# A change to a kernel

A Trainium2 kernel in Tile. Each change is traced through the code before it is run; then its result is given, and at the end why.

## The inputs

From the reference program:

~~~python
kernel_name = 'mk_decoder_postln_d2_seqx_r4_b2f78e'
~~~

The reference program's inputs, by name, type and shape:

~~~text
x: float32 [4, 1024, 256]
ctx_1024: float32 [4, 154, 256]
mask_BxS2_bk0: bool [4, 154]
L0_attn_w_in: float32 [768, 256]
L0_attn_b_in: float32 [768]
L0_attn_w_out: float32 [256, 256]
L0_attn_b_out: float32 [256]
L0_xattn_Wq: float32 [1024, 256]
L0_xattn_bq: float32 [1024]
L0_xattn_Wk: float32 [1024, 256]
L0_xattn_bk: float32 [1024]
L0_xattn_Wv: float32 [1024, 256]
L0_xattn_bv: float32 [1024]
L0_xattn_Wo: float32 [256, 1024]
L0_xattn_bo: float32 [256]
L0_ffn_w1: float32 [1024, 256]
L0_ffn_conv_w: float32 [1024, 1, 3]
L0_ffn_conv_b: float32 [1024]
L0_ffn_w2: float32 [256, 1024]
L1_attn_W_query: float32 [256, 256]
L1_attn_W_key: float32 [256, 256]
L1_attn_W_value: float32 [256, 256]
L1_xattn_Wq: float32 [256, 256]
L1_xattn_bq: float32 [256]
L1_xattn_Wkv: float32 [256, 512]
L1_xattn_bkv: float32 [512]
L1_xattn_Wo: float32 [256, 256]
L1_xattn_bo: float32 [256]
L1_ffn_W_r: float32 [256, 256]
L1_ffn_W_k: float32 [256, 256]
L1_ffn_W_v: float32 [256, 256]
L1_ffn_mu_r: float32 [256]
L1_ffn_mu_k: float32 [256]
~~~

## The kernel

This version passes the check below. Parts that the changes do not touch are left out, as marked.

~~~python
from contextlib import ExitStack
import concourse.bass as bass
import concourse.tile as tile
from concourse import mybir
from concourse.masks import make_causal_mask, make_identity
from concourse._compat import with_exitstack
F32 = mybir.dt.float32
BF16 = mybir.dt.bfloat16
U8 = mybir.dt.uint8
AF = mybir.ActivationFunctionType
ALU = mybir.AluOpType
AX = mybir.AxisListType
PSUM = bass.MemoryType.PSUM
P = 128
NB = 4
S = 1024
E = 256
LK = 154
NC = S // P
# ... lines 20 to 22 left out
RND = 12582912.0
@with_exitstack
def decoder_kernel(ctx: ExitStack, tc: tile.TileContext, a: dict, out: bass.AP):
    nc = tc.nc
    ctx.enter_context(nc.allow_non_contiguous_dma(reason="small strided parameter loads"))
    const = ctx.enter_context(tc.tile_pool(name="const", bufs=1))
    xpool = ctx.enter_context(tc.tile_pool(name="x", bufs=1))
    small = ctx.enter_context(tc.tile_pool(name="small", bufs=6))
# ... lines 31 to 35 left out
    def load(src, shape, tag, dtype=F32, pool=None):
        t = (pool or wpool).tile(shape, dtype, tag=tag, name=tag)
        nc.sync.dma_start(out=t, in_=src)
        return t
# ... lines 40 to 46 left out
        return load(src.partition_broadcast(P), [P, src.shape[0]], tag, pool=pool)
    xs = []
# ... lines 49 to 54 left out
        xs.append(xpool.tile([P, NC, E], F32, tag=f"x{b}", name=f"x{b}"))
# ... lines 56 to 72 left out
    ident = const.tile([P, P], F32, tag="ident", name="ident")
    make_identity(nc, ident)
    ident_bf = const.tile([P, P], BF16, tag="ident_bf", name="ident_bf")
# ... lines 76 to 89 left out
    def layernorm(b, dst=None, c0=0, n=NC, scalar=False):
        xb = xs[b][:, c0 : c0 + n, :]
# ... lines 92 to 113 left out
    def self_attention(wk, pss, psa):
        def pe(ins):
            tc.keep_in_program_order(ins)
        def mm(o, l, r, start, stop):
            pe(nc.tensor.matmul(o, l, r, start=start, stop=stop))
        def bank():
            return pss.tile([P, 512], F32, tag="s", name="s")
# ... lines 121 to 139 left out
        vts, nmps, nmts = [], [], []
# ... lines 141 to 155 left out
        events = []
        def at(when, f, *args):
            events.append((when, len(events), f, args))
        xTs, ons, sts, qss, pts, accs, ots = {}, {}, {}, {}, {}, {}, {}
        def x_transposed(b, e, q):
            if (e, q) == (0, 0):
                xTs[b] = wk.tile([P, 2, S], F32, tag="xT", name="xT", bufs=1)
            t = bank()
            for j in range(4):
                pe(nc.tensor.transpose(
                    t[:, j * P : (j + 1) * P], xs[b][:, 4 * q + j, e * P : (e + 1) * P], ident
                ))
            (nc.vector.tensor_copy, nc.scalar.copy)[e](xTs[b][:, e, q * 512 : (q + 1) * 512], t)
# ... lines 169 to 278 left out
        def b_unit(s, i, pair):
# ... lines 280 to 282 left out
            rows = [slice(64 * pair + 32 * g, 64 * pair + 32 * g + 32) for g in range(2)]
# ... lines 284 to 315 left out
        def weighted(s, i):
            b, t4 = divmod(s, 4)
            qh, pieces = b_sets[i]
            first, last = i in (0, 3), i in (2, 9)
# ... lines 320 to 333 left out
            if last:
                if qh == 0:
                    ots[s] = wk.tile([P, S], F32, tag="ot", name="ot")
                nc.scalar.copy(ots[s][:, qh * 512 : (qh + 1) * 512], acc)
        def normalised(s, i):
            b, t4 = divmod(s, 4)
            if t4 == 0 and i == 0:
                ons[b] = wk.tile([P, NC, E], F32, tag="on", name="on", bufs=1)
            ot = ots[s]
            c0 = 4 * i
            on = ons[b][:, :, t4 * 64 : (t4 + 1) * 64].rearrange("p c (g d) -> p c g d", g=4)
# ... lines 345 to 349 left out
            rs = small.tile([P, 4, 4], F32, tag="rs8", name="rs8", bufs=2)
# ... lines 351 to 357 left out
        def turned_back(b, e, q):
            if (e, q) == (0, 0):
                ots[b, "n"] = wk.tile([P, 2, S], F32, tag="onT", name="onT", bufs=1)
            t = bank()
            for j in range(4):
                pe(nc.tensor.transpose(
                    t[:, j * P : (j + 1) * P], ons[b][:, 4 * q + j, e * P : (e + 1) * P], ident
                ))
            nc.scalar.copy(ots[b, "n"][:, e, q * 512 : (q + 1) * 512], t)
        def out_projected(b, i):
            onT = ots[b, "n"]
            t = bank()
            for j in range(2):
                c = 2 * i + j
                for e in range(2):
                    mm(
                        t[:, j * E : (j + 1) * E],
                        onT[:, e, c * P : (c + 1) * P],
                        l0a_wo[:, e, :],
# ... lines 377 to 383 stand in the diff
            xb = xs[b][:, 2 * i : 2 * i + 2, :]
            nc.vector.scalar_tensor_tensor(xb, y, 0.0, xb, ALU.max, ALU.add)
            nc.vector.scalar_tensor_tensor(xb, y, 0.0, xb, ALU.min, ALU.add)
            if i % 2:
                layernorm(b, None, 2 * i - 2, 4)
        T = 20
        for b in range(NB):
            t0 = 4 * b * T
            for i in range(4):
                q, e = divmod(i, 2)
                if b:
                    at(t0 - 2 * T + (3.5, 7.5, 9.5, 11.5)[i], x_transposed, b, e, q)
                else:
                    at(-60 + i + q, x_transposed, b, e, q)
                at(t0 + (i // 2 - 1) * T + (3.5, 7.5)[i % 2], values, b, i)
                at(t0 + 5 * T + 3.5 + 4 * i, turned_back, b, e, q)
                at(t0 + (i // 2 + 7) * T + (11.5, 15.5)[i % 2] if b < 3 else t0 + 6 * T + i, out_projected, b, i)
        for i in range(2 * NB):
# ... lines 402 to 422 left out
        for s in range(4 * NB + 1):
# ... lines 424 to 430 left out
            if s > 0:
                at(s * T + 19, together, *[(b_unit, s - 1, 9, pair) for pair in range(2)])
        for _, _, f, args in sorted(events, key=lambda e: e[:2]):
            f(*args)
    with (
        tc.tile_pool(name="l0a", bufs=2, reuse_waits="tile") as wk,
        tc.tile_pool(name="ps_l0a", bufs=7, space=PSUM, reuse_waits="tile") as pss,
        tc.tile_pool(name="ps_l0o", bufs=1, space=PSUM, reuse_waits="tile") as psa,
    ):
        self_attention(wk, pss, psa)
    first_weights.close()
    more_weights = ExitStack()
    xwpool = more_weights.enter_context(tc.tile_pool(name="xw2", bufs=1, reuse_waits="tile"))
    l0x_wo = load_kxn("L0_xattn_wo", "xw3", xwpool)
    quantised = {}
    for name, c in (("L0_ffn_w1", 2), ("L0_ffn_w2", 8)):
        quantised[name] = (
# ... lines 448 to 485 stand in the diff
            nc.vector.tensor_reduce(asum, w, AX.X, ALU.add, apply_absolute_value=True)
            t = bank()
            pe(nc.tensor.matmul(t[:, 0:1], ones, asum, start=True, stop=True))
            wq, mean = quantised[name]
            nc.vector.tensor_scalar(mean, t[:, 0:1], 1.0 / (P * 2048), 1e-5, ALU.mult, ALU.max)
            sc = small.tile([P, 1], F32, tag="wsc", name="wsc")
            nc.vector.reciprocal(sc, mean)
            nc.vector.tensor_scalar(w, w, sc, RND, ALU.mult, ALU.add)
            nc.vector.tensor_scalar(w, w, RND, 1.0, ALU.subtract, ALU.min)
# ... lines 495 to 501 stand in the diff
                    t[:, j * P : (j + 1) * P], xs[b][:, 4 * q + j, e * P : (e + 1) * P], ident
                ))
            (nc.vector.tensor_copy, nc.scalar.copy)[e](xTs[b][:, e, q * 512 : (q + 1) * 512], t)
# ... lines 505 to 512 stand in the diff
                o = t[:, j // 2, (j % 2) * 256 : (j % 2) * 256 + LK]
# ... lines 514 to 531 stand in the diff
            for e in range(2):
                for g in range(4):
                    mm(
                        t[KR * g : KR * g + LR, :256].rearrange("p (t d) -> p t d", d=64),
                        ctxT[:, b, e, P:], wv[:, e, g], e == 0, e == 1,
                    )
# ... lines 538 to 544 stand in the diff
            b, qh, t4 = s // 8, s // 4 % 2, s % 4
            if i == 0:
                qts[s] = wk.tile([P, 2, 512], F32, tag="qt", name="qt")
            t = bank()
            t8 = 2 * t4 + i
            for e in range(2):
                mm(t, l0x_wq[:, e, t8 * P : (t8 + 1) * P], xTs[b][:, e, qh * 512 : qh * 512 + 512], e == 0, e == 1)
            nc.vector.tensor_scalar(qts[s][:, i, :], t, l0x_bq[:, t8 : t8 + 1], 0.125, ALU.add, ALU.mult)
        def scores(s, j):
            b, t4 = s // 8, s % 4
            t = slot().rearrange("p g (i n) -> p g i n", i=2)[:, :, :, :LK]
# ... lines 556 to 562 stand in the diff
            nc.vector.tensor_reduce(nmx.rearrange("p i g -> p g i"), t, AX.X, ALU.max, negate=True)
            u = wk.tile([P, 4, LK], F32, tag="u", name="u", bufs=3)
            for i in range(2):
                for g in range(2):
                    nc.scalar.activation(
                        u[:, 2 * i + g, :], t[:, g, i, :], AF.Exp,
                        bias=nmx[:, i, g : g + 1], accum_out=ssum[:, i, g : g + 1],
                    )
            nc.vector.reciprocal(rs, ssum)
            p = ps[(4 * s + j) % 5]
            rs = rs.rearrange("p i g -> p (i g)")
            for h in range(4):
                nc.gpsimd.tensor_scalar(
                    p[:, h * P : (h + 1) * P], u[:, h, :P], rs[:, h : h + 1], 1.0, ALU.mult, ALU.mult
                )
            nc.gpsimd.tensor_tensor(
                p[:, 4 * P :].rearrange("p (h n) -> p h n", h=4)[:, :, :LR],
                u[:, :, P:],
                rs.unsqueeze(2).to_broadcast([P, 4, LR]),
                ALU.mult,
            )
        def turned(s, j):
            if j == 0:
                pts[s] = wk.tile([P, 4, 512], F32, tag="pt", name="pt")
                prs[s] = wk.tile([P, 512], F32, tag="pr", name="pr")
            p = ps[(4 * s + j) % 5]
            t = bank()
            for h in range(4):
                pe(nc.tensor.transpose(t[:, h * P : (h + 1) * P], p[:, h * P : (h + 1) * P], ident))
            nc.vector.tensor_copy(pts[s][:, :, j * P : (j + 1) * P], t.rearrange("p (h n) -> p h n", h=4))
            t = bank()
            pe(nc.tensor.transpose(t[:, :P], p[:, 4 * P :], ident))
            nc.scalar.copy(prs[s][:, j * P : (j + 1) * P], t[:, :P])
        def weighted(s, i):
            b, t4 = s // 8, s % 4
# ... lines 598 to 607 stand in the diff
            c = 4 * qh + k
            for t8 in range(8):
                ot = ots[8 * b + 4 * qh + t8 // 2, t8 % 2]
                mm(t[:, :E], ot[:, k * P : (k + 1) * P], l0x_wo[:, t8, :], t8 == 0, t8 == 7)
# ... lines 612 to 656 stand in the diff
    l1x_w = load_kxn("L1_xattn_wqkv", "qkv")
    l1x_bq = load(a["L1_xattn_bq"], [P, 2], "bq")
    l1x_bk = load(a["L1_xattn_bk"], [P, 4], "bk")
    l1x_bv = load(a["L1_xattn_bv"], [P, 2], "bv")
    l1x_wo = load_kxn("L1_xattn_wo", "wo")
    l1x_bo = load_bcast("L1_xattn_bo", "bo")
    wr = load_kxn("L1_ffn_W_r", "fw1")
# ... lines 664 to 909 stand in the diff
        def mm(o, l, r, start, stop):
            pe(nc.tensor.matmul(o, l, r, start=start, stop=stop))
        def bank():
            return pss.tile([P, 512], F32, tag="s", name="s")
        LR = LK - P
        KR = 32
        bq4 = wk.tile([P, 2], F32, tag="bq4", name="bq4", bufs=1)
        nc.vector.tensor_scalar(bq4, l1x_bq, 0.25, None, ALU.mult)
# ... lines 918 to 921 left out
        nc.vector.tensor_reduce(
            row16, ident.rearrange("p (g r) -> p g r", g=4)[:, :, 16], AX.X, ALU.add
# ... lines 924 to 930 left out
        vts, vrs, krs, nmts = [], [], [], []
        for i in range(2):
# ... lines 933 to 936 left out
            vr = wk.tile([P, 4, P], F32, tag=f"vr{i}", name=f"vr{i}", bufs=1)
# ... lines 938 to 952 left out
        events = []
        def at(when, f, *args):
            events.append((when, len(events), f, args))
        xTs, bos, mfs, ons, kts, sts, qss, pts, ots = {}, {}, {}, {}, {}, {}, {}, {}, {}
# ... lines 957 to 969 left out
        def x_transposed(b, e, q):
            if (e, q) == (0, 0):
                xTs[b] = wk.tile([P, 2, S], F32, tag="xT", name="xT", bufs=1)
            t = bank()
            for j in range(4):
                pe(nc.tensor.transpose(
                    t[:, j * P : (j + 1) * P], xs[b][:, 4 * q + j, e * P : (e + 1) * P], ident
                ))
            (nc.vector.tensor_copy, nc.scalar.copy)[e](xTs[b][:, e, q * 512 : (q + 1) * 512], t)
        def keys(b, i):
            if i == 0:
                kts[b] = wk.tile([P, 4, LK], F32, tag="kt", name="kt")
            kt = kts[b]
            t = bank()
            for j in range(2):
                t4 = 2 * i + j
# ... lines 986 to 997 left out
            for g in range(4):
                rows = slice(32 * g, 32 * g + 32)
                nc.gpsimd.tensor_copy(krs[b % 2][rows, tiles, KR * g : KR * g + LR], kt[rows, tiles, P:])
        def values(b):
            t = bank()
            wv = l1x_w[:, :, 768 : 768 + E]
            for e in range(2):
                mm(t[:, :E], ctxT[:, b, e, :P], wv[:, e, :], e == 0, e == 1)
            nc.scalar.copy(vts[b % 2][:, :, 0:16], t[:, :E].rearrange("p (h d) -> p h d", h=H))
# ... lines 1007 to 1024 left out
        def queries(i, q):
            b, h = divmod(i, 2)
            if q == 0:
                sts[i] = wk.tile([P, S], F32, tag="sq", name="sq", bufs=1)
            t = bank()
            cols = slice(q * 512, (q + 1) * 512)
            for e in range(2):
                mm(t, l1x_w[:, e, h * P : (h + 1) * P], xTs[b][:, e, cols], e == 0, e == 1)
            nc.scalar.activation(sts[i][:, cols], t, AF.Identity, bias=bq4[:, h : h + 1], scale=0.25)
# ... lines 1034 to 1079 left out
            p = pts[s, qh, 4] = wk.tile([P, 512], F32, tag="pr", name="pr", bufs=3)
            nc.scalar.activation(p, t, AF.Exp)
        def weighted(s, qh):
            b, t4 = divmod(s, 4)
            acc = psa.tile([P, 512], F32, tag="o", name="acc")
            for g in range(4):
                mm(
                    acc[32 * g : 32 * g + 32, :], vts[b % 2][:, 4 * t4 + g, :], pts.pop((s, qh, g)),
                    True, False,
                )
            mm(acc, vrs[b % 2][:, t4, :], pts.pop((s, qh, 4)), False, True)
            if qh == 0:
                ots[s] = wk.tile([P, S], F32, tag="ot", name="ot")
            nc.scalar.copy(ots[s][:, qh * 512 : (qh + 1) * 512], acc)
# ... lines 1094 to 1096 left out
                ons[b] = wk.tile([P, NC, E], F32, tag="on", name="on", bufs=1)
# ... lines 1098 to 1112 left out
        def turned(b, e, q):
            if (e, q) == (0, 0):
                ots[b, "n"] = wk.tile([P, 2, S], F32, tag="xT", name="onT", bufs=1)
            t = bank()
            for j in range(4):
                pe(nc.tensor.transpose(
                    t[:, j * P : (j + 1) * P], ons[b][:, 4 * q + j, e * P : (e + 1) * P], ident
                ))
            nc.scalar.copy(ots[b, "n"][:, e, q * 512 : (q + 1) * 512], t)
# ... lines 1122 to 1187 left out
        T = 20
# ... lines 1189 to 1228 left out
        for _, _, f, args in sorted(events, key=lambda e: e[:2]):
            f(*args)
    with (
        tc.tile_pool(name="l1x", bufs=2, reuse_waits="tile") as wk,
        tc.tile_pool(name="ps_l1x", bufs=7, space=PSUM, reuse_waits="tile") as pss,
        tc.tile_pool(name="ps_l1y", bufs=1, space=PSUM, reuse_waits="tile") as psa,
# ... lines 1235 to 1249 left out
    w, bias = i["L0_attn_w_in"].T, i["L0_attn_b_in"]
    o["L0_attn_wqkv"] = w
    for n, key in enumerate(("bq", "bk")):
# ... lines 1253 to 1256 left out
    for key in ("q", "k", "v", "o"):
# ... lines 1258 to 1263 left out
    for key in ("query", "key"):
# ... lines 1265 to 1274 left out
    for key in ("W_r", "W_k", "W_v"):
# ... lines 1276 to 1278 left out
    for key in (
        "L0_attn_bq", "L0_attn_bk", "L0_attn_bv", "L0_xattn_bq", "L0_xattn_bk", "L0_xattn_bv", "L1_xattn_bq", "L1_xattn_bk", "L1_xattn_bv",
    ):
# ... lines 1282 to 1287 left out
    arrays, args = {}, {}
    for name, v in _laid_out(inputs).items():
        arrays[f"in_{name}_dram"] = v
        args[name] = nc.dram_tensor(
            f"in_{name}_dram", v.shape, mybir.dt.from_np(v.dtype), kind="ExternalInput"
        ).ap()
# ... lines 1294 to 1298 left out
~~~

## The check

Each version is built for the chip and then run in the instruction-level simulator with its race detector on. The run must end, and the outputs must be finite and agree with the reference within bounds. A version can fail by a data race, a semaphore race, a deadlock, NaN or inf, wrong values, a read of memory that it has not written, or a refusal by the build. The simulator fills memory that was never written with NaN and refuses most reads of bytes that still belong to an earlier tile. Tile gives a tile its slot at its first write; tiles of one tag take their slots in the order in which the code first writes them, while other ready work may be reordered; a deadlock over slots is found when the kernel is built. The race detector takes semaphore waits and drains, with what follows from them, as order. Queue order serves between TensorE's matmuls and transposes, except in the row-tile case below; on another engine it does not order a compute instruction's write after an earlier compute instruction's read, whatever the distance. It also counts as data races, when nothing orders them, two engines on one PSUM bank and 32-partition quadrant, reads included; two matmuls from different row tiles of one tiling mode into one bank and quadrant; and two Pool instructions in which different Q7 cores both read or both write the same 16 partitions, the cores being counted from each operand's start partition. A wait on an engine's compute instruction covers its earlier compute instructions. Most reads of SBUF or PSUM bytes last written under another tensor's name are refused, padding included.

## Change 1, to the kernel above

~~~diff
--- before.py
+++ after.py
@@ -377,7 +377,7 @@
                         e == 0,
                         e == 1,
                     )
-            y = wk.tile([P, 2, E], F32, tag="y0", name="y0", bufs=1)
+            y = wk.tile([P, 2, 512], F32, tag="p", name="y0", bufs=6)[:, :, :E]
             nc.vector.tensor_tensor(
                 y, t.rearrange("p (c n) -> p c n", c=2), bo2.unsqueeze(1).to_broadcast([P, 2, E]), ALU.add
             )
@@ -448,38 +448,43 @@
             fpool.tile([P, c, 2048 // c], BF16, tag=name, name=name),
             fpool.tile([P, 1], F32, tag=name + "_mean", name=name + "_mean"),
         )
-    def wide_cross_attention(wk, pss, pst):
-        def pe(ins):
-            tc.keep_in_program_order(ins)
-        def mm(o, l, r, start, stop):
-            pe(nc.tensor.matmul(o, l, r, start=start, stop=stop))
+    def pe(ins):
+        tc.keep_in_program_order(ins)
+    def mm(o, l, r, start, stop):
+        pe(nc.tensor.matmul(o, l, r, start=start, stop=stop))
+    events = []
+    def at(when, f, *args):
+        events.append((when, len(events), f, args))
+    def run_events():
+        for _, _, f, args in sorted(events, key=lambda e: e[:2]):
+            f(*args)
+        events.clear()
+    def banks_of(pss, pst):
         def slot():
             return pss.tile([P, 2, 512], F32, tag="s", name="s")
-        def bank():
-            return pst.tile([P, 512], F32, tag="t", name="t")
+        def bank(dtype=F32):
+            n = 512 if dtype == F32 else 1024
+            return pst.tile([P, n], dtype, tag="t", name="t")
+        return slot, bank
+    def wide_cross_attention(wk, wf, slot, bank):
         LR = LK - P
         KR = 32
-        ps, vrs = [], []
+        ps = []
         for i in range(5):
             p = wk.tile([P, 4 * P + 4 * KR], F32, tag=f"p{i}", name=f"p{i}", bufs=1)
             nc.gpsimd.memset(p, 0.0)
             ps.append(p)
-        for i in range(2):
-            vr = wk.tile([P, 4, P], F32, tag=f"vr{i}", name=f"vr{i}", bufs=1)
-            nc.gpsimd.memset(vr, 0.0)
-            vrs.append(vr)
+        vr = wk.tile([P, 4, P], F32, tag="vr", name="vr", bufs=1)
+        nc.gpsimd.memset(vr, 0.0)
         bo2 = wk.tile([P, E], F32, tag="bo2", name="bo2", bufs=1)
         def output_bias():
             t = bank()
             for p8 in range(8):
                 mm(t[:, :E], l0x_bv[:, p8 : p8 + 1].to_broadcast([P, P]), l0x_wo[:, p8, :], p8 == 0, p8 == 7)
             nc.vector.tensor_tensor(bo2, t[:, :E], l0x_bo, ALU.add)
-        events = []
-        def at(when, f, *args):
-            events.append((when, len(events), f, args))
         xTs, kts, vts, qts, pts, prs, ots, rss = {}, {}, {}, {}, {}, {}, {}, {}
         def weight_quant(name):
-            w = wk.tile([P, 2048], F32, tag="wf", name="wf", bufs=1)
+            w = wf.tile([P, 8, E], F32, tag="gt", name="wf", bufs=1).rearrange("p c n -> p (c n)")
             src = a[name].rearrange("(c p) n -> p c n", p=P)
             nc.sync.dma_start(out=w.rearrange("p (c n) -> p c n", c=src.shape[1]), in_=src)
             asum = small.tile([P, 1], F32, tag="asum", name="asum")
@@ -495,7 +500,7 @@
             nc.gpsimd.tensor_scalar(wq.rearrange("p c n -> p (c n)"), w, -1.0, 0.0, ALU.max, ALU.add)
         def x_transposed(b, e, q):
             if (e, q) == (0, 0):
-                xTs[b] = wk.tile([P, 2, S], F32, tag="xT", name="xT")
+                xTs[b] = wk.tile([P, 2, S], F32, tag="xT", name="xT", bufs=1)
             t = bank()
             for j in range(4):
                 pe(nc.tensor.transpose(
@@ -505,8 +510,7 @@
         def biased(b, c):
             nc.gpsimd.tensor_tensor(xs[b][:, c, :], xs[b][:, c, :], bo2, ALU.add)
         def keys(b, i):
-            if i == 0:
-                kts[b] = wk.tile([P, 8, LK], F32, tag="kt", name="kt")
+            kt = kts[b, i] = wk.tile([P, 4, LK], F32, tag=f"kt{i}", name=f"kt{i}", bufs=1)
             t = slot()
             for j in range(4):
                 t8 = 4 * i + j
@@ -514,18 +518,17 @@
                 for e in range(2):
                     mm(o, l0x_wk[:, e, t8 * P : (t8 + 1) * P], ctxT[:, b, e, :], e == 0, e == 1)
             nc.vector.tensor_tensor(
-                kts[b][:, 4 * i : 4 * i + 4, :],
+                kt,
                 t.rearrange("p a (c n) -> p (a c) n", c=2)[:, :, :LK],
                 l0x_bk[:, 4 * i : 4 * i + 4].unsqueeze(2).to_broadcast([P, 4, LK]),
                 ALU.add,
             )
         def values(b, n):
-            if n == 0:
-                vts[b] = wk.tile([P, 16, 64], F32, tag="v", name="v")
+            vts[b, n] = wk.tile([P, 8, 64], F32, tag=f"v{n}", name=f"v{n}", bufs=1)
             t = bank()
             for e in range(2):
                 mm(t, ctxT[:, b, e, :P], l0x_wv[:, e, n * 512 : (n + 1) * 512], e == 0, e == 1)
-            nc.scalar.copy(vts[b][:, 8 * n : 8 * n + 8, :].rearrange("p h d -> p (h d)"), t)
+            nc.scalar.copy(vts[b, n].rearrange("p h d -> p (h d)"), t)
         def last_values(b):
             t = bank()
             wv = l0x_wv.rearrange("p e (t g d) -> p e g t d", g=4, d=64)
@@ -538,7 +541,7 @@
             for g in range(4):
                 rows = slice(KR * g, KR * g + LR)
                 (nc.vector.tensor_copy, nc.scalar.copy)[g % 2](
-                    vrs[b % 2][rows, :, 64 * (g % 2) : 64 * (g % 2) + 64],
+                    vr[rows, :, 64 * (g % 2) : 64 * (g % 2) + 64],
                     t[rows, :256].rearrange("p (t d) -> p t d", d=64),
                 )
         def queries(s, i):
@@ -556,7 +559,7 @@
             for i in range(2):
                 for g in range(2):
                     rows = slice(64 * g, 64 * g + 64)
-                    mm(t[:, g, i, :], qts[s][rows, i, j * P : (j + 1) * P], kts[b][rows, 2 * t4 + i, :], True, True)
+                    mm(t[:, g, i, :], qts[s][rows, i, j * P : (j + 1) * P], kts[b, t4 // 2][rows, 2 * (t4 % 2) + i, :], True, True)
             nmx = small.tile([P, 2, 2], F32, tag="nmx", name="nmx")
             ssum = small.tile([P, 2, 2], F32, tag="ssum", name="ssum")
             rs = small.tile([P, 2, 2], F32, tag="rs", name="rs")
@@ -598,10 +601,10 @@
             pt, pr = pts[s], prs[s]
             o = bank()
             for g in range(2):
-                mm(o[64 * g : 64 * g + 64, :], vts[b][:, 4 * t4 + 2 * i + g, :], pt[:, 2 * i + g, :], True, False)
+                mm(o[64 * g : 64 * g + 64, :], vts[b, t4 // 2][:, 4 * (t4 % 2) + 2 * i + g, :], pt[:, 2 * i + g, :], True, False)
             rows = slice(64 * i, 64 * i + 64)
-            mm(o, vrs[b % 2][rows, t4, :], pr[rows, :], False, True)
-            ots[s, i] = wk.tile([P, 512], F32, tag="ot", name="ot", bufs=15)
+            mm(o, vr[rows, t4, :], pr[rows, :], False, True)
+            ots[s, i] = wk.tile([P, 512], F32, tag="ot", name="ot", bufs=13)
             nc.scalar.copy(ots[s, i], o)
         def out_projected(b, qh, k):
             t = bank()
@@ -612,45 +615,303 @@
             nc.vector.tensor_tensor(xs[b][:, c, :], t[:, :E], xs[b][:, c, :], ALU.add)
             if k == 3:
                 layernorm(b, None, 4 * qh, 4)
-        at(5.7, output_bias)
-        at(36.5, weight_quant, "L0_ffn_w1")
-        at(68.5, weight_quant, "L0_ffn_w2")
+        at(6.7, output_bias)
+        at(20.5, weight_quant, "L0_ffn_w1")
+        at(36.5, weight_quant, "L0_ffn_w2")
         for b in range(NB):
             t0 = 32 * b
             for i in range(4):
-                at(t0 - 9.5 + i, x_transposed, b, i % 2, i // 2)
+                at(t0 - (4.9, 4.5, 2.5, 1.5)[i], x_transposed, b, i % 2, i // 2)
             for c in range(NC):
-                at(t0 + 6 + c, biased, b, c)
+                at(t0 + 7 + c, biased, b, c)
             for i in range(2):
-                at(t0 - 5.7 + 2 * i, keys, b, i)
-                at(t0 + 0.5 + i, values, b, i)
-            at(t0 + 2.5, last_values, b)
+                at(t0 + (1.5 if i else -5.7), keys, b, i)
+                at(t0 + (7.5 if i else 0.5), values, b, i)
+            at(t0 + 7.55, last_values, b)
         for s in range(8 * NB):
             for j in range(4):
                 at(4 * s + j, scores, s, j)
-                at(4 * s + j + 2.4, turned, s, j)
+                at(4 * s + j + 3.4, turned, s, j)
             for i in range(2):
                 at(4 * s - 3.4 + 2 * i, queries, s, i)
-                at(4 * s + 7.6 + 2 * i, weighted, s, i)
+                at(4 * s + 8.6 + 2 * i, weighted, s, i)
             if s % 4 == 3:
                 for k in range(4):
                     last = s == 8 * NB - 1
-                    at(4 * s + (9.7 + k if last else (14.45, 18.45, 22.45, 24.45)[k]), out_projected, s // 8, s // 4 % 2, k)
-        for _, _, f, args in sorted(events, key=lambda e: e[:2]):
-            f(*args)
-    with (
-        tc.tile_pool(name="l0x", bufs=2, reuse_waits="tile") as wk,
-        tc.tile_pool(name="ps_l0x", bufs=2, space=PSUM, reuse_waits="tile") as pss,
-        tc.tile_pool(name="ps_l0t", bufs=4, space=PSUM, reuse_waits="tile") as pst,
-    ):
-        wide_cross_attention(wk, pss, pst)
+                    at(4 * s + (10.7 + k if last else 14.45 + 2 * k), out_projected, s // 8, s // 4 % 2, k)
+    def feed_forward(wf, bank):
+        w1q, w1m = quantised["L0_ffn_w1"]
+        w2q, w2m = quantised["L0_ffn_w2"]
+        cw = load(a["L0_ffn_conv_w"], [P, 8, 3], "cw", pool=wf)
+        cb = load(a["L0_ffn_conv_b"], [P, 8], "cb", pool=wf)
+        scs, dqs, xqTs, rows, edges, gts, ams, sc2s, dq2s, gqs, sts = ({} for _ in range(11))
+        Q = 4
+        N = S // Q
+        def act_scales(amax, wmean):
+            n = amax.shape[1]
+            am = small.tile([P, n], F32, tag=f"am{n}", name="am", bufs=2)
+            nc.vector.tensor_scalar(am, amax, 1e-5, None, ALU.max)
+            sc = small.tile([P, n], F32, tag=f"sc{n}", name="sc", bufs=2)
+            nc.vector.reciprocal(sc, am)
+            nc.vector.tensor_scalar(sc, sc, 127.0, None, ALU.mult)
+            dq = small.tile([P, n], F32, tag=f"dq{n}", name="dq", bufs=2)
+            nc.vector.tensor_scalar(dq, am, wmean, 1.0 / 127.0, ALU.mult, ALU.mult)
+            return sc, dq
+        def token_scales(b):
+            amax = small.tile([P, NC], F32, tag="amax", name="amax", bufs=2)
+            nc.vector.tensor_reduce(amax, xs[b], AX.X, ALU.max, apply_absolute_value=True)
+            scs[b], dqs[b] = act_scales(amax, w1m)
+        def quantised_x(b, q):
+            if q == 0:
+                xqTs[b] = wf.tile([P, 2, S], BF16, tag="xqT", name="xqT", bufs=1)
+            t = bank(BF16)
+            xr = wf.tile([P, 4, E], F32, tag="xr", name="xr", bufs=1)
+            nc.vector.tensor_tensor(
+                xr, xs[b][:, 4 * q : 4 * q + 4, :],
+                scs[b][:, 4 * q : 4 * q + 4].unsqueeze(2).to_broadcast([P, 4, E]), ALU.mult,
+            )
+            xq = wf.tile([P, 4, E], BF16, tag="xq", name="xq", bufs=1)
+            nc.vector.tensor_scalar(xq, xr, RND, RND, ALU.add, ALU.subtract)
+            for e in range(2):
+                for j in range(4):
+                    o = t[:, e * 512 + j * P : e * 512 + (j + 1) * P]
+                    pe(nc.tensor.transpose(o, xq[:, j, e * P : (e + 1) * P], ident_bf))
+            nc.scalar.copy(xqTs[b][:, :, q * 512 : (q + 1) * 512], t.rearrange("p (e n) -> p e n", e=2))
+        def token_rows(b, q):
+            if q == 0:
+                rows[b] = wf.tile([P, S], F32, tag="dqr", name="dqr", bufs=1)
+            t = bank()
+            for j in range(4):
+                c = 4 * q + j
+                pe(nc.tensor.transpose(
+                    t[:, j * P : (j + 1) * P], dqs[b][:, c : c + 1].to_broadcast([P, P]), ident
+                ))
+            nc.scalar.copy(rows[b][:, q * 512 : (q + 1) * 512], t)
+        def edge_tokens(b):
+            t = bank()
+            beside = lambda r: r[:, N - 1 : N - 1 + 3 * N].rearrange("p (q n) -> p q n", n=N)[:, :, 0:2]
+            for hc in range(8):
+                o = t[:, 8 * hc : 8 * hc + 6].rearrange("p (q n) -> p q n", n=2)
+                for e in range(2):
+                    mm(o, w1q[:, e, hc * P : (hc + 1) * P], beside(xqTs[b][:, e, :]), e == 0, e == 1)
+            ed = edges[b] = wf.tile([P, 8, 3, 2], F32, tag="ed", name="ed", bufs=1)
+            dq = small.tile([P, 3, 2], F32, tag="dqe", name="dqe", bufs=2)
+            nc.vector.tensor_copy(dq, beside(rows[b]))
+            nc.vector.tensor_tensor(
+                ed.rearrange("p c q n -> p c (q n)"),
+                t[:, :64].rearrange("p (c n) -> p c n", c=8)[:, :, :6],
+                dq.rearrange("p q n -> p (q n)").unsqueeze(1).to_broadcast([P, 8, 6]), ALU.mult,
+            )
+            for n in range(2):
+                nc.vector.tensor_tensor(
+                    ed[:, :, :, n], ed[:, :, :, n],
+                    cw[:, :, 2 * n : 2 * n + 1].to_broadcast([P, 8, 3]), ALU.mult,
+                )
+        def hidden(b, r, m):
+            if m == 0:
+                gts[b, r] = wf.tile([P, 8, N], F32, tag="gt", name="gt", bufs=1)
+            g2 = gts[b, r]
+            t = bank()
+            for i in range(2):
+                hc = 2 * m + i
+                for e in range(2):
+                    mm(
+                        t[:, i * N : (i + 1) * N], w1q[:, e, hc * P : (hc + 1) * P],
+                        xqTs[b][:, e, r * N : (r + 1) * N], e == 0, e == 1,
+                    )
+            ht = wf.tile([P, 2, N], F32, tag="ht", name="ht", bufs=2)
+            nc.vector.tensor_tensor(
+                ht, t.rearrange("p (i n) -> p i n", i=2),
+                rows[b][:, r * N : (r + 1) * N].unsqueeze(1).to_broadcast([P, 2, N]), ALU.mult,
+            )
+            for i in range(2):
+                hc = 2 * m + i
+                g = g2[:, hc, :]
+                nc.scalar.activation(
+                    g, ht[:, i, :], AF.Identity, bias=cb[:, hc : hc + 1], scale=cw[:, hc, 1:2]
+                )
+                nc.vector.scalar_tensor_tensor(
+                    g[:, 1:], ht[:, i, : N - 1], cw[:, hc, 0:1], g[:, 1:], ALU.mult, ALU.add
+                )
+                nc.vector.scalar_tensor_tensor(
+                    g[:, : N - 1], ht[:, i, 1:], cw[:, hc, 2:3], g[:, : N - 1], ALU.mult, ALU.add
+                )
+        def gated(b, r):
+            g = gts[b, r]
+            if r > 0:
+                nc.vector.tensor_tensor(g[:, :, 0], g[:, :, 0], edges[b][:, :, r - 1, 0], ALU.add)
+            if r < Q - 1:
+                nc.vector.tensor_tensor(g[:, :, N - 1], g[:, :, N - 1], edges[b][:, :, r, 1], ALU.add)
+            nc.scalar.activation(g, g, AF.Silu)
+            am = ams[b, r] = wf.tile([P, N], F32, tag="am", name="am", bufs=1)
+            nc.vector.tensor_reduce(
+                am, g.rearrange("p c n -> p n c"), AX.X, ALU.max, apply_absolute_value=True
+            )
+        def hidden_scales(b, r):
+            t = bank()
+            for j in range(2):
+                pe(nc.tensor.transpose(t[:, j * P : (j + 1) * P], ams[b, r][:, j * P : (j + 1) * P], ident))
+            amax = small.tile([P, 2], F32, tag="amax2", name="amax2", bufs=2)
+            nc.vector.tensor_reduce(amax, t[:, :N].rearrange("p (j n) -> p j n", j=2), AX.X, ALU.max)
+            sc2s[b, r], dq2s[b, r] = act_scales(amax, w2m)
+        def quantised_hidden(b, r):
+            t = bank()
+            for j in range(2):
+                pe(nc.tensor.transpose(
+                    t[:, j * P : (j + 1) * P], sc2s[b, r][:, j : j + 1].to_broadcast([P, P]), ident
+                ))
+            g = gts[b, r]
+            nc.vector.tensor_tensor(g, g, t[:, :N].unsqueeze(1).to_broadcast([P, 8, N]), ALU.mult)
+            gqs[b, r] = wf.tile([P, 8, N], BF16, tag="gq", name="gq", bufs=1)
+            nc.vector.tensor_scalar(gqs[b, r], g, RND, RND, ALU.add, ALU.subtract)
+        def fed_forward(b, r):
+            t = bank()
+            for i in range(2):
+                for hc in range(8):
+                    mm(
+                        t[:, i * E : (i + 1) * E], gqs[b, r][:, hc, i * P : (i + 1) * P], w2q[:, hc, :],
+                        hc == 0, hc == 7,
+                    )
+            for i in range(2):
+                xb = xs[b][:, 2 * r + i, :]
+                nc.vector.scalar_tensor_tensor(
+                    xb, t[:, i * E : (i + 1) * E], dq2s[b, r][:, i : i + 1], xb, ALU.mult, ALU.add
+                )
+            layernorm(b, None, 2 * r, 2)
+        def schedule(b, t0, length):
+            def on(share, f, *args):
+                at(t0 + length * share / 100.0, f, b, *args)
+            on(0, token_scales)
+            for q in range(2):
+                on(3 + 2 * q, quantised_x, q)
+                on(5.5 + 2 * q, token_rows, q)
+            on(9, edge_tokens)
+            for r in range(Q):
+                u = 11 + 21 * r
+                for m in range(4):
+                    on(u + 2 * m, hidden, r, m)
+                on(u + 8, gated, r)
+                on(u + 14, hidden_scales, r)
+                on(u + 16.5, quantised_hidden, r)
+                on(u + 22, fed_forward, r)
+        return schedule
+    def wide_self_attention(wk, slot, bank, T, start):
+        am_w = wk.tile([P, 2, E], F32, tag="aw", name="aw", bufs=1)
+        def joined_weight():
+            t = slot()
+            for m in range(2):
+                for e in range(2):
+                    mm(t[:, m, :E], l1a_wqT[:, e, m * P : (m + 1) * P], l1a_wkT[:, e, :], e == 0, e == 1)
+            nc.vector.tensor_scalar(am_w, t[:, :, :E], 0.0625, None, ALU.mult)
+        xTs, qts, vts, pts, ptTs = {}, {}, {}, {}, {}
+        def x_transposed(b, e):
+            if e == 0:
+                xTs[b] = wk.tile([P, 2, S], F32, tag="xT", name="xT", bufs=2)
+            t = slot()
+            for c in range(NC):
+                pe(nc.tensor.transpose(
+                    t[:, c // 4, (c % 4) * P : (c % 4 + 1) * P], xs[b][:, c, e * P : (e + 1) * P], ident
+                ))
+            nc.scalar.copy(xTs[b][:, e, :], t.rearrange("p a n -> p (a n)"))
+        def queries(b, m):
+            if m == 0:
+                qts[b] = wk.tile([P, 2, S], F32, tag="qt", name="qt")
+            t = slot()
+            for q in range(2):
+                for e in range(2):
+                    mm(
+                        t[:, q, :], am_w[:, e, m * P : (m + 1) * P], xTs[b][:, e, q * 512 : (q + 1) * 512],
+                        e == 0, e == 1,
+                    )
+            nc.scalar.copy(qts[b][:, m, :], t.rearrange("p a n -> p (a n)"))
+        def values(b, i):
+            if i == 0:
+                vts[b] = wk.tile([P, NC, E], F32, tag="v", name="v")
+            t = slot()
+            for j in range(4):
+                c = 4 * i + j
+                for e in range(2):
+                    mm(
+                        t[:, j // 2, (j % 2) * E : (j % 2 + 1) * E], xTs[b][:, e, c * P : (c + 1) * P],
+                        l1a_wv[:, e, :], e == 0, e == 1,
+                    )
+            nc.scalar.copy(
+                vts[b][:, 4 * i : 4 * i + 4, :], t.rearrange("p a (c n) -> p (a c) n", c=2)
+            )
+        def scores(b, c):
+            t = slot()
+            for q in range(2):
+                for m in range(2):
+                    mm(
+                        t[:, q, :], xTs[b][:, m, c * P : (c + 1) * P], qts[b][:, m, q * 512 : (q + 1) * 512],
+                        m == 0, m == 1,
+                    )
+            s = t.rearrange("p a n -> p (a n)")
+            nmx = small.tile([P, 1], F32, tag="nmx1", name="nmx1")
+            ssum = small.tile([P, 1], F32, tag="ssum1", name="ssum1")
+            rs = small.tile([P, 1], F32, tag="rs1", name="rs1")
+            nc.vector.tensor_reduce(nmx, s, AX.X, ALU.max, negate=True)
+            p = wk.tile([P, S], F32, tag="p", name="p", bufs=3)
+            nc.scalar.activation(p, s, AF.Exp, bias=nmx, accum_out=ssum)
+            nc.vector.reciprocal(rs, ssum)
+            pts[b, c] = p, rs
+        def turned(b, c):
+            p, _ = pts[b, c]
+            pt = ptTs[b, c] = wk.tile([P, NC, P], F32, tag="pt", name="pt", bufs=3)
+            for q in range(2):
+                t = bank()
+                for j in range(4):
+                    i = 4 * q + j
+                    pe(nc.tensor.transpose(t[:, j * P : (j + 1) * P], p[:, i * P : (i + 1) * P], ident))
+                (nc.vector.tensor_copy, nc.scalar.copy)[q](
+                    pt[:, 4 * q : 4 * q + 4, :], t.rearrange("p (j n) -> p j n", j=4)
+                )
+        def weighted(b, c):
+            _, rs = pts.pop((b, c))
+            pt = ptTs.pop((b, c))
+            y = bank()
+            for i in range(NC):
+                mm(y[:, :E], pt[:, i, :], vts[b][:, i, :], i == 0, i == NC - 1)
+            nc.vector.scalar_tensor_tensor(
+                xs[b][:, c, :], y[:, :E], rs, xs[b][:, c, :], ALU.mult, ALU.add
+            )
+            if c % 4 == 3:
+                layernorm(b, None, c - 3, 4, True)
+        at(start - 0.01, joined_weight)
+        for b in range(NB):
+            t0 = start + T * (b + 0.2)
+            on = lambda share, f, *args: at(t0 + T * share / 100.0, f, *args)
+            for e in range(2):
+                on(-19 + 1.5 * e if b == 0 else -26 + 7 * e, x_transposed, b, e)
+                on(-16 + 4 * e if b == 0 else -12.5 + 9 * e, queries, b, e)
+                on(5.5 + 9 * e, values, b, e)
+            for c in range(NC):
+                on(6 + 11.5 * c, scores, b, c)
+                on(6 + 11.5 * c + 11, turned, b, c)
+                on(6 + 11.5 * c + 15, weighted, b, c)
+    ps_stack = ExitStack()
+    slot, bank = banks_of(
+        ps_stack.enter_context(tc.tile_pool(name="ps_ms", bufs=2, space=PSUM, reuse_waits="tile")),
+        ps_stack.enter_context(tc.tile_pool(name="ps_mt", bufs=4, space=PSUM, reuse_waits="tile")),
+    )
+    ff_stack = ExitStack()
+    wf = ff_stack.enter_context(tc.tile_pool(name="ffn", bufs=1, side="right", reuse_waits="tile"))
+    schedule = feed_forward(wf, bank)
+    with tc.tile_pool(name="l0x", bufs=2, reuse_waits="tile") as wk:
+        wide_cross_attention(wk, wf, slot, bank)
+        start, T = 139.0, 25.0
+        ends = (54.0, 92.0, 130.0, start + 1.2 * T, start + 2.8 * T)
+        for b in range(NB):
+            schedule(b, ends[b], ends[b + 1] - ends[b])
+        later = [e for e in events if e[0] >= start]
+        events[:] = [e for e in events if e[0] < start]
+        run_events()
+        events[:] = later
     more_weights.close()
     second_weights.close()
     wpool = ctx.enter_context(tc.tile_pool(name="w2", bufs=1, reuse_waits="tile"))
     mid_weights = ExitStack()
     mpool = mid_weights.enter_context(tc.tile_pool(name="w3", bufs=1, reuse_waits="tile"))
-    cw = load(a["L0_ffn_conv_w"], [P, 8, 3], "cw", pool=mpool)
-    cb = load(a["L0_ffn_conv_b"], [P, 8], "cb", pool=mpool)
     l1a_wqT = load_kxn("L1_attn_W_query", "aw1", mpool)
     l1a_wkT = load_kxn("L1_attn_W_key", "aw2", mpool)
     l1a_wv = load_kxn("L1_attn_W_value", "aw3", mpool)
@@ -664,246 +925,12 @@
     wkk = load_kxn("L1_ffn_W_k", "fw2")
     wv = load_kxn("L1_ffn_W_v", "fw3")
     mus = load(a["L1_ffn_mu"], [P, 2, 2], "mus")
-    def feed_forward_and_attention(wk, pss, pst, psf):
-        def pe(ins):
-            tc.keep_in_program_order(ins)
-        def mm(o, l, r, start, stop):
-            pe(nc.tensor.matmul(o, l, r, start=start, stop=stop))
-        def slot():
-            return pss.tile([P, 2, 512], F32, tag="s", name="s")
-        def bank():
-            return pst.tile([P, 512], F32, tag="t", name="t")
-        def fbank(dtype=F32):
-            return psf.tile([P, 512], dtype, tag="f", name="f")
-        w1q, w1m = quantised["L0_ffn_w1"]
-        w2q, w2m = quantised["L0_ffn_w2"]
-        hts = []
-        for i in range(2):
-            ht = wk.tile([P, S + 2], F32, tag=f"ht{i}", name=f"ht{i}", bufs=1)
-            nc.gpsimd.memset(ht[:, 0:1], 0.0)
-            nc.gpsimd.memset(ht[:, S + 1 : S + 2], 0.0)
-            hts.append(ht)
-        events = []
-        def at(when, f, *args):
-            events.append((when, len(events), f, args))
-        scs, dqs, sc2s, dq2s, xqTs, rows, gts, ams, gqs = {}, {}, {}, {}, {}, {}, {}, {}, {}
-        def act_scales(amax, wmean):
-            am = small.tile([P, NC], F32, tag="am", name="am", bufs=2)
-            nc.vector.tensor_scalar(am, amax, 1e-5, None, ALU.max)
-            sc = small.tile([P, NC], F32, tag="sc", name="sc", bufs=4)
-            nc.vector.reciprocal(sc, am)
-            nc.vector.tensor_scalar(sc, sc, 127.0, None, ALU.mult)
-            dq = small.tile([P, NC], F32, tag="dq", name="dq", bufs=4)
-            nc.vector.tensor_scalar(dq, am, wmean, 1.0 / 127.0, ALU.mult, ALU.mult)
-            return sc, dq
-        def token_scales(b):
-            amax = small.tile([P, NC], F32, tag="amax", name="amax", bufs=2)
-            nc.vector.tensor_reduce(amax, xs[b], AX.X, ALU.max, apply_absolute_value=True)
-            scs[b], dqs[b] = act_scales(amax, w1m)
-        def quantised_x(b, q):
-            if q == 0:
-                xqTs[b] = wk.tile([P, 2, S], BF16, tag="xqT", name="xqT", bufs=1)
-            ts = [fbank(BF16) for _ in range(2)]
-            xr = wk.tile([P, 4, E], F32, tag="xr", name="xr", bufs=1)
-            nc.vector.tensor_tensor(
-                xr, xs[b][:, 4 * q : 4 * q + 4, :],
-                scs[b][:, 4 * q : 4 * q + 4].unsqueeze(2).to_broadcast([P, 4, E]), ALU.mult,
-            )
-            xq = wk.tile([P, 4, E], BF16, tag="xq", name="xq", bufs=1)
-            nc.vector.tensor_scalar(xq, xr, RND, RND, ALU.add, ALU.subtract)
-            for j in range(4):
-                for e in range(2):
-                    pe(nc.tensor.transpose(ts[e][:, j * P : (j + 1) * P], xq[:, j, e * P : (e + 1) * P], ident_bf))
-            for e in range(2):
-                nc.scalar.copy(xqTs[b][:, e, q * 512 : (q + 1) * 512], ts[e])
-        def token_rows(b, kind, tag, q):
-            if q == 0:
-                rows[b, tag] = wk.tile([P, S], F32, tag=tag, name=tag, bufs=1)
-            t = fbank()
-            vals = kind[b]
-            for j in range(4):
-                c = 4 * q + j
-                pe(nc.tensor.transpose(
-                    t[:, j * P : (j + 1) * P], vals[:, c : c + 1].to_broadcast([P, P]), ident
-                ))
-            nc.scalar.copy(rows[b, tag][:, q * 512 : (q + 1) * 512], t)
-        def hidden(b, hc):
-            if hc == 0:
-                gts[b] = wk.tile([P, 8, S], F32, tag="gt", name="gt", bufs=1)
-                ams[b] = wk.tile([P, S], F32, tag="am1", name="am1", bufs=1)
-            ht = hts[hc % 2]
-            for q in range(2):
-                t = fbank()
-                cols = slice(q * 512, (q + 1) * 512)
-                for e in range(2):
-                    mm(t, w1q[:, e, hc * P : (hc + 1) * P], xqTs[b][:, e, cols], e == 0, e == 1)
-                nc.vector.tensor_tensor(
-                    ht[:, 1 + q * 512 : 1 + (q + 1) * 512], t, rows[b, "dq"][:, cols], ALU.mult
-                )
-            g = gts[b][:, hc, :]
-            nc.scalar.activation(
-                g, ht[:, 1 : S + 1], AF.Identity, bias=cb[:, hc : hc + 1], scale=cw[:, hc, 1:2]
-            )
-            nc.vector.scalar_tensor_tensor(g, ht[:, 0:S], cw[:, hc, 0:1], g, ALU.mult, ALU.add)
-            nc.vector.scalar_tensor_tensor(g, ht[:, 2 : S + 2], cw[:, hc, 2:3], g, ALU.mult, ALU.add)
-        def gated(b, i):
-            g = gts[b][:, 4 * i : 4 * i + 4, :].rearrange("p c s -> p (c s)")
-            nc.scalar.activation(g, g, AF.Silu)
-            for hc in range(4 * i, 4 * i + 4):
-                ab = ams[b] if hc == 0 else wk.tile([P, S], F32, tag="ab", name="ab")
-                nc.scalar.activation(ab, gts[b][:, hc, :], AF.Abs)
-                if hc > 0:
-                    nc.vector.tensor_tensor(ams[b], ams[b], ab, ALU.max)
-        def hidden_scales(b, q):
-            if q == 0:
-                scs[b, "a"] = small.tile([P, NC], F32, tag="amax2", name="amax2", bufs=2)
-            t = fbank()
-            for j in range(4):
-                c = 4 * q + j
-                pe(nc.tensor.transpose(t[:, j * P : (j + 1) * P], ams[b][:, c * P : (c + 1) * P], ident))
-            nc.vector.tensor_reduce(
-                scs[b, "a"][:, 4 * q : 4 * q + 4], t.rearrange("p (j n) -> p j n", j=4), AX.X, ALU.max
-            )
-            if q == 1:
-                sc2s[b], dq2s[b] = act_scales(scs[b, "a"], w2m)
-        def quantised_hidden(b, hc):
-            if hc == 0:
-                gqs[b] = wk.tile([P, 8, S], BF16, tag="gq", name="gq", bufs=1)
-            g = gts[b][:, hc, :]
-            nc.vector.tensor_tensor(g, g, rows[b, "sc"], ALU.mult)
-            nc.vector.tensor_scalar(gqs[b][:, hc, :], g, RND, RND, ALU.add, ALU.subtract)
-        def fed_forward(b, k):
-            t = fbank()
-            for i in range(2):
-                c = 2 * k + i
-                for hc in range(8):
-                    mm(
-                        t[:, i * E : (i + 1) * E], gqs[b][:, hc, c * P : (c + 1) * P], w2q[:, hc, :],
-                        hc == 0, hc == 7,
-                    )
-            for i in range(2):
-                c = 2 * k + i
-                xb = xs[b][:, c, :]
-                nc.vector.scalar_tensor_tensor(
-                    xb, t[:, i * E : (i + 1) * E], dq2s[b][:, c : c + 1], xb, ALU.mult, ALU.add
-                )
-            if k % 2:
-                layernorm(b, None, 2 * k - 2, 4, True)
-        am_w = wk.tile([P, 2, E], F32, tag="aw", name="aw", bufs=1)
-        def joined_weight():
-            t = slot()
-            for m in range(2):
-                for e in range(2):
-                    mm(t[:, m, :E], l1a_wqT[:, e, m * P : (m + 1) * P], l1a_wkT[:, e, :], e == 0, e == 1)
-            nc.vector.tensor_scalar(am_w, t[:, :, :E], 0.0625, None, ALU.mult)
-        xTs, qts, vts, pts, ptTs = {}, {}, {}, {}, {}
-        def x_transposed(b, e):
-            if e == 0:
-                xTs[b] = wk.tile([P, 2, S], F32, tag="xT", name="xT", bufs=1)
-            t = slot()
-            for c in range(NC):
-                pe(nc.tensor.transpose(
-                    t[:, c // 4, (c % 4) * P : (c % 4 + 1) * P], xs[b][:, c, e * P : (e + 1) * P], ident
-                ))
-            nc.scalar.copy(xTs[b][:, e, :], t.rearrange("p a n -> p (a n)"))
-        def queries(b, m):
-            if m == 0:
-                qts[b] = wk.tile([P, 2, S], F32, tag="qt", name="qt", bufs=1)
-            t = slot()
-            for q in range(2):
-                for e in range(2):
-                    mm(
-                        t[:, q, :], am_w[:, e, m * P : (m + 1) * P], xTs[b][:, e, q * 512 : (q + 1) * 512],
-                        e == 0, e == 1,
-                    )
-            nc.scalar.copy(qts[b][:, m, :], t.rearrange("p a n -> p (a n)"))
-        def values(b, i):
-            if i == 0:
-                vts[b] = wk.tile([P, NC, E], F32, tag="v", name="v", bufs=1)
-            t = slot()
-            for j in range(4):
-                c = 4 * i + j
-                for e in range(2):
-                    mm(
-                        t[:, j // 2, (j % 2) * E : (j % 2 + 1) * E], xTs[b][:, e, c * P : (c + 1) * P],
-                        l1a_wv[:, e, :], e == 0, e == 1,
-                    )
-            nc.scalar.copy(
-                vts[b][:, 4 * i : 4 * i + 4, :], t.rearrange("p a (c n) -> p (a c) n", c=2)
-            )
-        def scores(b, c):
-            t = slot()
-            for q in range(2):
-                for m in range(2):
-                    mm(
-                        t[:, q, :], xTs[b][:, m, c * P : (c + 1) * P], qts[b][:, m, q * 512 : (q + 1) * 512],
-                        m == 0, m == 1,
-                    )
-            s = t.rearrange("p a n -> p (a n)")
-            nmx = small.tile([P, 1], F32, tag="nmx1", name="nmx1")
-            ssum = small.tile([P, 1], F32, tag="ssum1", name="ssum1")
-            rs = small.tile([P, 1], F32, tag="rs1", name="rs1")
-            nc.vector.tensor_reduce(nmx, s, AX.X, ALU.max, negate=True)
-            p = wk.tile([P, S], F32, tag="p", name="p", bufs=3)
-            nc.scalar.activation(p, s, AF.Exp, bias=nmx, accum_out=ssum)
-            nc.vector.reciprocal(rs, ssum)
-            pts[b, c] = p, rs
-        def turned(b, c):
-            p, _ = pts[b, c]
-            pt = ptTs[b, c] = wk.tile([P, NC, P], F32, tag="pt", name="pt")
-            for q in range(2):
-                t = bank()
-                for j in range(4):
-                    i = 4 * q + j
-                    pe(nc.tensor.transpose(t[:, j * P : (j + 1) * P], p[:, i * P : (i + 1) * P], ident))
-                nc.scalar.copy(pt[:, 4 * q : 4 * q + 4, :], t.rearrange("p (j n) -> p j n", j=4))
-        def weighted(b, c):
-            _, rs = pts.pop((b, c))
-            pt = ptTs.pop((b, c))
-            y = bank()
-            for i in range(NC):
-                mm(y[:, :E], pt[:, i, :], vts[b][:, i, :], i == 0, i == NC - 1)
-            nc.vector.scalar_tensor_tensor(
-                xs[b][:, c, :], y[:, :E], rs, xs[b][:, c, :], ALU.mult, ALU.add
-            )
-            if c % 4 == 3:
-                layernorm(b, None, c - 3, 4, True)
-        T = 100
-        at(T - 5, joined_weight)
-        for b in range(NB):
-            t0 = b * T
-            early = 30 if b else 0
-            at(t0 - early, token_scales, b)
-            for q in range(2):
-                at(t0 + 2 + 2 * q - early, quantised_x, b, q)
-                at(t0 + 5.5 + q - early, token_rows, b, dqs, "dq", q)
-                at(t0 + 28 + 21 * q, gated, b, q)
-                at(t0 + 56 + q, hidden_scales, b, q)
-                at(t0 + 59 + q, token_rows, b, sc2s, "sc", q)
-            for hc in range(8):
-                at(t0 + 8 + 4.5 * hc, hidden, b, hc)
-                at(t0 + 60.5 + 0.1 * hc, quantised_hidden, b, hc)
-            for k in range(4):
-                at(t0 + 82 + 2 * k, fed_forward, b, k)
-            t0 += T
-            for e in range(2):
-                at(t0 + 1.5 * e, x_transposed, b, e)
-                at(t0 + 3 + 4 * e, queries, b, e)
-                at(t0 + 11 + 4 * e, values, b, e)
-            for c in range(NC):
-                at(t0 + 19 + 9 * c, scores, b, c)
-                at(t0 + 19 + 9 * c + 11, turned, b, c)
-                at(t0 + 19 + 9 * c + 14, weighted, b, c)
-        for _, _, f, args in sorted(events, key=lambda e: e[:2]):
-            f(*args)
-    with (
-        tc.tile_pool(name="mid", bufs=2, reuse_waits="tile") as wk,
-        tc.tile_pool(name="ps_ms", bufs=2, space=PSUM, reuse_waits="tile") as pss,
-        tc.tile_pool(name="ps_mt", bufs=2, space=PSUM, reuse_waits="tile") as pst,
-        tc.tile_pool(name="ps_mf", bufs=2, space=PSUM, reuse_waits="tile") as psf,
-    ):
-        feed_forward_and_attention(wk, pss, pst, psf)
+    with tc.tile_pool(name="mid", bufs=2, reuse_waits="tile") as wk:
+        wide_self_attention(wk, slot, bank, T, start)
+        run_events()
     mid_weights.close()
+    ff_stack.close()
+    ps_stack.close()
     def cross_attention_and_feed_forward(wk, pss, psa):
         def pe(ins):
             tc.keep_in_program_order(ins)
~~~

### Trace

1. Hunks in order.
   - `out_projected` of self-attention: `y` moves from tag `y0` (2 KiB) to tag `p`, `[P, 2, 512]`, `bufs=6`, sliced to `:E`.
   - `pe`, `mm`, `events` and `at` move to the outer scope, and `run_events` is new there. `banks_of` gives `slot` (2 × 4 KiB) and `bank` (4 × 2 KiB, or 1024 BF16).
   - `wide_cross_attention`: one `vr`, `kt0/kt1`, `v0/v1` and `xT` at `bufs=1`, `ot` 15 to 13, the weight staging in `wf` tag `gt`, new event times.
   - `feed_forward`: rewritten in four 256-token blocks, with edge terms and pool `ffn` on the right side.
   - `wide_self_attention`: split out, with `xT/qt/v` two deep and `pt` three deep.
   - The driver splits events at 139. `cw/cb` move to `wf`. The old combined function and its pool `ps_mf` go.

2. PSUM space. `slot` is 2 × 2 banks and `bank` is 4 × 1, together 8 banks, which is all of PSUM. The self-attention pools close in their `with` before `ps_stack` opens, and `ps_stack.close()` precedes the last phase's 7 + 1 banks. It fits.

3. SBUF space in the l0x phase, bytes per partition.
   - Now l0x holds p 12800, vr 2048, bo2 1024, xT 8192, kt 4928, v 4096, qt 8192, u 7392, pt 16384, pr 4096, ot 26624, in all 95776.
   - ffn holds gt 8192, xqT 4096, xr 4096, xq 2048, dqr 4096, ed 192, ht 4096, am 1024, gq 4096, cw/cb 128, in all 32064. The sum is 127840.
   - Before, l0x was 127328. Growth is 512 plus a little in `small`. The other pools are left out, so the total cannot be formed. The mid phase falls from about 135 KB to about 110 KB including ffn.

4. Is `kt` at one buffer overwritten before its last use? `kt0` of b is written at 32b-5.7. Its readers have `t4 // 2 == 0`, the last being s = 8b+5, j = 3 at 32b+23, and the next write is at 32b+26.3. `kt1` is written at 32b+1.5, first read at 32b+8, last read at 32b+31, and rewritten at 32b+33.5. The index `2 * (t4 % 2) + i` in half `t4 // 2` equals the old `2 * t4 + i`.

5. `v0` is written at 32b+0.5 and read from 8.6 to 30.6; the next write is at 32.5. `v1` is written at 32b+7.5, while the previous batch's last `weighted` is at 32b-4+10.6 = 32b+6.6. `vr` is written at 7.55, after 6.6 and before the first read at 8.6. Only the same rows and columns are rewritten, so the memset zeros elsewhere stay. Every one of these reuses follows its readers in program order.

6. `xT`: the last `queries` of b-1 is at 32b-5.4, and the first transpose is at 32b-4.9. `queries(8b, 0)` at 32b-3.4 needs q = 0 for both e, which come at -4.9 and -4.5. The q = 1 half arrives at -1.5 and is needed at 12.6. `biased` starts at 32b+7, after the transposes, and `output_bias` at 6.7 precedes batch 0's first `biased`.

7. Can `ot` with 13 slots deadlock? Group g allocates at 16g+8.6, then every 2, up to 22.6. Its `out_projected` runs at 26.45, 28.45, 30.45 and 32.45. Group g+1 allocates at 24.6, 26.6, 28.6 and 30.6 before 32.45, so 12 are live and the next comes at 32.6. In the last group `weighted(31, 1)` at 134.6 precedes 134.7. Twelve never exceeds thirteen. `pt`: `turned(s+2, 0)` at 4s+11.4 follows `weighted(s, 1)` at 4s+10.6. The `ps` ring is rewritten at +5 after the read at +3.4.

8. Does any event using l0x tiles fall at or after 139, when its pool is closed? The latest is `out_projected` at 124+10.7+3 = 137.7. `joined_weight` at 138.99 is added only after the first `run_events`, so it runs in the second one. Feed-forward events straddling 139 touch `wf`, `small`, `xs`, the quantised weights, the constants and PSUM `bank` tiles, none of them in l0x, and `wf` lives until `ff_stack.close()`.

9. Feed-forward against its inputs. Batch 0 is normalised by 48.45 and starts at 54; batch 1 by 80.45 against 92; batch 2 by 112.45 against 130; batch 3 by 137.7 against 169. The weights are quantised at 20.5 and 36.5. Attention transposes come at 139.25, 162.5, 187.5 and 212.5, each after its batch's feed-forward (b = 2 ends at 167.4, b = 3 at 207.4). The five `ends` cover `b + 1`.

10. Single buffers in `ffn`. `gt` for r+1 is written at u+21, after its last read at u+16.5. `gq` is written at u+16.5, after the previous `fed_forward` at u+1. `am` is read at u+14 and next written at u+29. `ed`, `dqr` and `xqT` finish by 82 percent, before the next batch. `weight_quant` uses the same 8 KiB `gt` slot earlier, with 2048 elements in both layouts.

11. Edge values. `r[:, 255:1023]` in rows of 256 gives tokens 255/256, 511/512 and 767/768. n = 0 is scaled by tap 0 and added to column 0 of block r from edge r-1. n = 1 is scaled by tap 2 and added to column N-1 of block r from edge r. The inner taps cover `g[:, 1:]` and `g[:, : N - 1]`, so the sequence ends keep zero padding. Only the six written columns of each eight are read from PSUM.

12. Operands. The BF16 bank holds eight 128-column transposes, 2 KiB in all. The Trainium skill's PSUM page says a 2-byte transpose fills aligned word pairs at unit step and even length, so each element lands at its address. Sequential `start=True` groups in one bank finish before the next begins, so cleared bits cost nothing. `quantised_hidden` and `hidden` take one PSUM input each on VectorE. GpSimd gains no PSUM operand.

13. `y` under tag `p`. Only `:E` of each row is written and read, by VectorE. Could it lock? It joins the `p` order, and its reads follow in the same function. The `p` allocations and their consumers lie in omitted lines, so the rotation is unprinted.

14. `wide_self_attention`. `p` and `pt` have three slots, with at most one of each live in program order: scores at 6+11.5c, turned +11, weighted +15. `v` of b is last read at 1.5 percent of the next period, and its other slot is written at 5.5. `queries` follow both transposes for b = 0 (-19, -17.5, then -16) and later (-26, -19, then -12.5). The two `xT` slots suffice.

15. `layernorm(b, None, 2 * r, 2)` uses n = 2. Its body is left out, but c0 and n parameterise the slice `xs[b][:, c0 : c0 + n, :]`. Pool sides of the earlier weight pools are also not printed.

16. No printed line yields a failure. The riskiest new access is the one-deep `vr`/`v1` rewrite at 32b+7.5, which closes because `at(4 * s + 8.6 + 2 * i, weighted, s, i)` puts the last old read at 6.6. What remains is unseen space, pool sides and the `p` ring. The forecast is a pass.

Verdict before the run: it passes the check (chance of passing: 77 in 100).

### Result

The version passed the check. It also gave the right result on a Trainium2 chip.

## Why change 1 passed

A near version read memory that it had not written, or went out of bounds:

~~~text
RuntimeError: Attempt to read data for sbuf tensor qt_14124 (id: 1430) accessed memory that's potentially conflicting with
  - p4_7652 (line 474, id: 516)
  - vr_7654 (line 477, id: 517)
~~~

From that version to this one:

~~~diff
--- before.py
+++ after.py
@@ -880,10 +880,10 @@
         at(start - 0.01, joined_weight)
         for b in range(NB):
-            t0 = start + T * b
+            t0 = start + T * (b + 0.2)
             on = lambda share, f, *args: at(t0 + T * share / 100.0, f, *args)
             for e in range(2):
-                on(1.5 * e if b == 0 else -26 + 7 * e, x_transposed, b, e)
-                on(3 + 4 * e if b == 0 else -12.5 + 9 * e, queries, b, e)
-                on(11 + 4 * e if b == 0 else 5.5 + 9 * e, values, b, e)
+                on(-19 + 1.5 * e if b == 0 else -26 + 7 * e, x_transposed, b, e)
+                on(-16 + 4 * e if b == 0 else -12.5 + 9 * e, queries, b, e)
+                on(5.5 + 9 * e, values, b, e)
             for c in range(NC):
                 on(6 + 11.5 * c, scores, b, c)
@@ -901,5 +901,5 @@
         wide_cross_attention(wk, wf, slot, bank)
         start, T = 139.0, 25.0
-        ends = (54.0, 92.0, 130.0, start + 1.1 * T, start + 2.7 * T)
+        ends = (54.0, 92.0, 130.0, start + 1.2 * T, start + 2.8 * T)
         for b in range(NB):
             schedule(b, ends[b], ends[b + 1] - ends[b])
~~~

The weakest place is the order of `queries(0, 1)` and `scores(0, 0)` in `wide_self_attention`. `queries(b, m)` writes only `qts[b][:, m, :]`, while `scores` reads both halves, m = 0 and 1. Events run by sorted time, so a score placed before the second `queries` reads bytes that no earlier instruction wrote in that tile, and Tile has no earlier write to make it wait for.

In the passing version, batch 0 has `t0` = 139 + 25·0.2 = 144. `on(-16 + 4 * e if b == 0 ...)` places `queries` at 140 and 141, and `on(6 + 11.5 * c, scores, b, c)` places the first score at 145.5. Later batches have -12.5 and -3.5 against 6.

In the near version `t0` was 139 and the queries shares were 3 and 7: 139.75 and 140.75, with the first score at 140.5, between them. The message names a read of `qt_14124` over bytes of `p4_7652` and `vr_7654`, tiles of the closed `l0x` pool. `queries(0, 0)` at 139.75 had already written m = 0, so the bytes are in the unwritten m = 1 half. Only batch 0 had this inversion.

The deciding rule, that most reads of bytes still belonging to an earlier tile are refused, comes from the check and the message. In the kernel before the change, queries at 3 and 7 and scores from 19 kept the order.

The trace in hindsight. The forecast was right, but no step compared the queries with the scores. Step 14 came nearest: it placed `queries` after both transposes and quoted scores at "6+11.5c", yet never set the second `queries` share (-12) against the first score (6), the order the near version broke. Step 16 named the `vr`/`v1` rewrite as riskiest; 7.5 and 7.55 against 6.6 and 8.6 do hold.



Step 13 (the `p` ring), step 15 (the body of `layernorm`) and the unseen space in steps 3 and 16 rested on left-out lines. The pass settles them for the build and simulator; the separate chip run gave the right result.

To carry over. When a change re-times events that are sorted into program order, compute for each tile written in parts the time of the last part's write and of the first read of the whole tile, separately for a first iteration that has its own offsets.
